# A change to a kernel

A Trainium2 kernel in raw Bass. Each change is traced through the code before it is run; then its result is given, and at the end why.

## The kernel

This version passes the check below. Parts that the changes do not touch are left out, as marked.

~~~python
import numpy as np
# ... lines 2 to 8 stand in the diff
    ACT = mybir.ActivationFunctionType
    AX = mybir.AxisListType.X
    P = 128
    D, N_ALL = x_t.shape
    T = gamma_t.shape[0]
    B = N_ALL // T
    NT = T // P
    HALF = T // 2
    NH, RPB = rpb_rev.shape
    DH = D // NH
    G = B * NH
    PARTS = 3
    E = b2_rows.shape[0] // PARTS
    HID = wide_pack.shape[0]
    MAXROW = 96
    RING = 4
    VC = 32
    FW = 2 * P
    CH = 512
# ... lines 28 to 33 left out
    ds = bass.ds
# ... lines 35 to 39 left out
    with ctx:
        def sb(name, shape, dt):
            return ctx.enter_context(nc.sbuf_tensor(name, shape, dt))
        def sem(name):
            return ctx.enter_context(nc.semaphore(name))
        gamma_sb = sb("gamma_sb", [P, NT, T], fp32)
        x_all = sb("x_all", [KX, N_ALL], fp32)
        tok_w = sb("tok_w", [D, tok_pack.shape[1]], fp32)
        A = D + 1
        wq_t, wk_t, wv_t = (tok_w[:, A * i:A * (i + 1)] for i in range(3))
        wo_s = tok_w[:, 3 * A:3 * A + D]
# ... lines 51 to 66 stand in the diff
        b2_rest = sb("b2_rest", [PARTS * E, D], fp32)
        b2_p = sb("b2_p", [P, PARTS, D], bf16)
        rpb_s = sb("rpb_s", [NH, RPB], fp32)
        f_diff = sb("f_diff", [NH, FW], fp32)
        f_rest = sb("f_rest", [NH, FW], fp32)
        f_p = sb("f_p", [NH, PARTS, FW], bf16)
# ... lines 73 to 75 left out
        pick = sb("pick", [P, E, HID], bf16)
        rank = sb("rank", [P, B * NT, E], fp32)
# ... lines 78 to 88 left out
        gated = sb("gated", [P, 4, HALF], fp32)
        ret_t = sb("ret_t", [P, HALF], fp32)
        y_s = sb("y_s", [P, NT, D], fp32)
        neg_s = sb("neg_s", [P, NT, D], fp32)
        h_all = sb("h_all", [P, B * NT, D], fp32)
# ... lines 94 to 103 left out
        hn_t = sb("hn_t", [D + 1, T], fp32)
# ... lines 105 to 107 left out
        qk_l = sb("qk_l", [P, T], bf16)
        v_pad = sb("v_pad", [P, NH, NT, VC], fp32)
        q_ring = sb("q_ring", [P, RING, T], bf16)
        k_ring = sb("k_ring", [P, RING, T], bf16)
        x_ring = sb("x_ring", [P, RING, PARTS, P], bf16)
        v_ring = sb("v_ring", [P, RING, NT, VC], fp32)
        probs = sb("probs", [P, 4, T], fp32)
        nmax = sb("nmax", [P, 2, NT], fp32)
        max_rest = sb("max_rest", [P, 2, NT], fp32)
        max_p = sb("max_p", [P, 2, PARTS, NT], bf16)
        max_t = sb("max_t", [PARTS * NT, P], bf16)
# ... lines 119 to 126 stand in the diff
        eq = sb("eq", [P, B * NT, E], fp32)
        hot1 = sb("hot1", [P, B * NT, E], fp32)
        hot2 = sb("hot2", [P, B * NT, E], fp32)
# ... lines 130 to 134 left out
        den = sb("den", [P, B * NT], fp32)
        w_top1 = sb("w_top1", [P, B * NT], fp32)
        w_top2 = sb("w_top2", [P, B * NT], fp32)
# ... lines 138 to 150 stand in the diff
        small_loaded = sem("small_loaded")
        aug_loaded = sem("aug_loaded")
        x_loaded = [sem(f"x_loaded{b}") for b in range(B)]
# ... lines 154 to 198 left out
        qk_stored = [sem(f"qk_stored{i}") for i in range(PARTS)]
# ... lines 200 to 213 left out
        o_turned = sem("o_turned")
        o_normed = sem("o_normed")
        wt_cleared = sem("wt_cleared")
# ... lines 217 to 227 stand in the diff
        lg_read = sem("lg_read")
        gap_ready = sem("gap_ready")
        e_gap_ready = sem("e_gap_ready")
# ... lines 231 to 234 left out
        hid_ready = [sem(f"hid_ready{i}") for i in range(2)]
# ... lines 236 to 238 left out
        ye_copied = sem("ye_copied")
        ffn_done = sem("ffn_done")
        half_added = sem("half_added")
        out_ready = sem("out_ready")
# ... lines 243 to 255 left out
        def _(sp):
            sp.dma_start(tok_w[:, :], tok_pack).then_inc(tok_w_loaded, 16)
            sp.dma_start(x_all[0:D, 0:T], x_t[:, 0:T]).then_inc(x_loaded[0], 16)
            gamma_v = gamma_t.rearrange("(s p) t -> p s t", p=P)
            sp.dma_start(gamma_sb[:, 0:2, :], gamma_v[:, 0:2, :]).then_inc(gamma_loaded[0], 16)
            sp.dma_start(wide_w[:, :], wide_pack).then_inc(wide_loaded, 16)
            sp.dma_start(gamma_sb[:, 2:4, :], gamma_v[:, 2:4, :]).then_inc(gamma_loaded[1], 16)
            sp.dma_start(x_all[0:D, T:2 * T], x_t[:, T:2 * T]).then_inc(x_loaded[1], 16)
            for i in range(2, NT // 2):
# ... lines 265 to 270 stand in the diff
                sp.dma_start(x_all[0:D, T * b:T * (b + 1)], x_t[:, T * b:T * (b + 1)]).then_inc(x_loaded[b], 16)
            for counter in (*exp_done, *pv_done, *o_copied, *max_turned, *out_stored):
                sp.sem_inc(counter, 1)
            sp.wait_ge(f_ready, 1)
            for b in range(B):
                sp.dma_start(f_scratch[NH * b:NH * b + NH, :, :], f_p[:, :, :]).then_inc(f_stored, 16)
            def load_head(g, u):
                rows = PARTS * DH
                keys = qk_scratch[ds(g, 1), 1, :, :, :].rearrange("o i d t -> o (i d) t")
                sp.dma_start(k_ring[0:PARTS * rows, u, :],
                             keys.to_broadcast([PARTS, rows, T])).then_inc(operands[u], 16)
                for i in range(PARTS):
                    q_i = qk_scratch[ds(g, 1), 0, i, :, :]
                    sp.dma_start(q_ring[rows * i:rows * (i + 1), u, :],
                                 q_i.to_broadcast([PARTS, DH, T])).then_inc(operands[u], 16)
# ... lines 286 to 289 left out
                sp.dma_start(v_ring[:, u, :, :],
                             v_scratch[ds(g, 1), :, :].rearrange("o p n -> (o p) n")).then_inc(values_loaded[u], 16)
            def send_max_rows(n, u):
                sp.wait_ge(max_copied, n + 1)
                sp.dma_start(q_ring[MAXROW:MAXROW + PARTS, u, :], max_t[:, :]).then_inc(max_rows[u], 16)
            for b in range(B):
# ... lines 296 to 299 left out
                sp.wait_ge(qk_h_ready, b + 1)
                store_parts(0, qk_h)
                sp.wait_ge(qk_m_ready, b + 1)
# ... lines 303 to 305 left out
                sp.wait_ge(v_pad_ready, b + 1)
                sp.dma_start(v_scratch[NH * b:NH * b + NH, :, :].rearrange("h p n -> p h n"),
                             v_pad[:, :, :, :].rearrange("p h m c -> p h (m c)")).then_inc(v_stored, 16)
                sp.wait_ge(qk_l_ready, b + 1)
                store_parts(2, qk_l)
                if b == 0:
                    for i in range(PARTS):
                        sp.wait_ge(qk_stored[i], 2 * 16)
                    sp.wait_ge(v_stored, 16)
                    sp.wait_ge(f_stored, 16 * B)
                    sp.wait_ge(pads_ready, 1)
                    for u in range(RING):
                        load_head(u, u)
            for i in range(PARTS):
                sp.wait_ge(qk_stored[i], 2 * 16 * B)
            sp.wait_ge(v_stored, 16 * B)
            def attend_sp(it, first, last):
                for u in range(RING):
                    if not (last and u == RING - 1):
                        send_max_rows(it * RING + (u + 1), (u + 1) % RING)
                    if not (first and u == 0) and not (last and u > 0):
                        sp.wait_ge(o_copied[(u - 1) % RING], it + (2 if u else 1))
                        load_head(it * RING + (u - 1 + RING), (u - 1) % RING)
            attend_sp(0, True, False)
# ... lines 330 to 335 stand in the diff
                    sp.dma_start(out_v[:, ds(c2 * (2 * CH // P) + i * (CH // P), CH // P), :],
                                 out_s[:, i, :, :]).then_inc(out_stored[i], 16)
            for i in range(2):
                sp.wait_ge(out_stored[i], 16 * (NCH // 2) + 1)
        @block.gpsimd
        def _(pool):
            seq = [0]
            def after(ins):
                seq[0] += 1
                ins.then_inc(pool_seq, 1)
                pool.wait_ge(pool_seq, seq[0])
            gp = nc.gpsimd
            def ones_where(m, base, pattern, mult):
                return gp.affine_select(out=m, in_=m, compare_op=ALU.not_equal, fill=1.0, base=base,
                                        pattern=pattern, channel_multiplier=mult)
            after(gp.memset(ident[:, :], 0.0))
            ones_where(ident[:, :], 0, [[-1, P]], 1).then_inc(ident_ready, 1)
            for m, value in ((f_diff[:, :], 0.0), (b2_p[:, :, :], 0.0), (q_ring[D:P, :, :], 0.0),
                             (k_ring[D:P, :, :], 0.0), (k_ring[MAXROW:MAXROW + PARTS, :, :], 1.0)):
# ... lines 355 to 361 stand in the diff
            pool.wait_ge(pads_ready, 1)
            for m in (ident_b[:, :], pick[:, :, :]):
                after(gp.memset(m, 0.0))
            after(ones_where(ident_b[:, :], 0, [[-1, P]], 1))
            after(ones_where(flip_b[:, :], 1 - P, [[1, P]], 1))
# ... lines 367 to 372 stand in the diff
                over, add = (inv_d, eps_s) if n < B else (inv_d2, eps2_s)
                pool.wait_ge(var_ready, n + 1)
                gp.tensor_tensor(varm[:, par, :], var[:, par, :], over[:, :], ALU.mult).then_inc(vare_ready, 1)
                pool.wait_ge(vare_ready, n * 2 + 1)
                gp.tensor_tensor(vare[:, par, :], varm[:, par, :], add[:, :], ALU.add).then_inc(vare_ready, 1)
                pool.wait_ge(vare_ready, n * 2 + 2)
                return gp.tensor_tensor(rstd[:, par, :], vare[:, par, :], half_pow[:, :], ALU.pow)
            for b in range(B):
                power(b).then_inc(rstd_ready, 1)
            def split_maxima(g2):
                for v in range(2):
# ... lines 384 to 391 left out
                    p0, p1, p2 = (max_p[:, v, i, :] for i in range(PARTS))
                    step(1, gp.tensor_tensor(p0, nmax[:, v, :], zeros[:, :], ALU.add))
                    step(2, gp.tensor_tensor(max_rest[:, v, :], nmax[:, v, :], p0, ALU.subtract))
                    step(3, gp.tensor_tensor(p1, max_rest[:, v, :], zeros[:, :], ALU.add))
                    gp.tensor_tensor(p2, max_rest[:, v, :], p1, ALU.subtract).then_inc(max_split, 1)
            split_maxima(0)
# ... lines 398 to 409 stand in the diff
            def square(n):
                act.wait_ge(xc_ready, n + 1)
                act.wait_ge(var_ready, n)
                A.activation(sq[:, :, :], xc[:, n % 2, :, :], ACT.Square).then_inc(sq_ready, 1)
            def flat(a, b, rows=P):
                return ps[0:rows, a:b, :].rearrange("p a n -> p (a n)")
            def leave_g(b):
# ... lines 417 to 419 left out
                A.activation(g_t[:, b % 2, :], flat(4, 6, KX), ACT.Copy).then_inc(g_copied, 1)
                act.wait_ge(vt_projected, b + 1)
                act.wait_ge(v_turned, b)
                A.activation(vt_s[:, :], ps[:, 6, :], ACT.Copy).then_inc(vt_copied, 1)
            def leave_v(b):
# ... lines 425 to 427 left out
                A.activation(v_s[:, b % 2, :, :].rearrange("p (j c) d -> p c j d", j=2),
                             ps[:, 7, :].rearrange("p (c j d) -> p c j d", j=2, d=D),
                             ACT.Copy).then_inc(v_copied, 1)
            act.wait_ge(folded, 1)
            act.wait_ge(w_cleared, 1)
            A.activation(wqk[0:D + 1, 0:D + 1], ps[0:D + 1, 3, 0:D + 1], ACT.Copy).then_inc(folded_copied, 1)
            A.activation(wvo[0:D + 1, :], ps[0:D + 1, 3, P:P + D], ACT.Copy).then_inc(folded_copied, 1)
            leave_g(0)
            leave_v(0)
            def max_rows_copy(turned, par, sent, sent_slot):
                act.wait_ge(max_turned[par], turned + 1)
                if sent is not None:
                    act.wait_ge(max_rows[sent_slot], sent)
                A.activation(max_t[:, :], max_ps, ACT.Copy).then_inc(max_copied, 1)
            for b in range(B + 1):
                for u in range(2 * NT):
                    n = b - 1
                    if u == 0 and b > 0:
                        act.wait_ge(tok_summed, b * 2 * NT)
                        act.wait_ge(y_turned, n)
                        A.activation(ret_t[:, :], ps[:, 3, :], ACT.Copy).then_inc(ret_copied, 1)
# ... lines 449 to 454 left out
                    if u == 10 and b > 0:
# ... lines 456 to 458 left out
                        A.activation(hn_t[0:D, :], flat(4, 6, D), ACT.Copy).then_inc(hn_t_copied, 1)
                    if u == 12 and b > 0:
# ... lines 461 to 463 left out
                        A.activation(qk_h[:, :], flat(6, 8), ACT.Identity,
                                     scale=qk_scale[:, 0:1]).then_inc(qk_h_ready, 1)
                        act.wait_ge(vv_done, b)
                        A.activation(vv_t[:, :], ps[:, 4, :], ACT.Copy).then_inc(vv_copied, 1)
                    if u == 13 and b > 0:
                        act.wait_ge(qk_r_ready, b)
                        act.wait_ge(qk_stored[1], n * 2 * 16)
                        A.activation(qk_m[:, :], qk_rest[:, :], ACT.Copy).then_inc(qk_m_ready, 1)
# ... lines 472 to 481 left out
            def output_copy(g, u):
                act.wait_ge(pv_done[3], g * (NT // 4) + 1)
                act.wait_ge(o_turned, g - 1)
                A.activation(o_t[:, :], ps[:, PVB, 0:2 * P], ACT.Copy).then_inc(o_copied[(u - 1) % RING], 1)
            def attend_act(it, first, last):
                for u in range(RING):
                    g = it * RING + u
                    for s in range(NT):
# ... lines 490 to 495 left out
                        if s == 1 and not (first and u == 0):
# ... lines 497 to 503 left out
            output_copy(G, 0)
            def logits_copy(h):
                act.wait_ge(routed, 2 * h + 2)
# ... lines 507 to 518 stand in the diff
                             ).then_inc(e_gap_ready, 1)
            def weights_copy(b):
                h, k = b // 2, b % 2
                act.wait_ge(w_turned, h + 1)
# ... lines 523 to 529 stand in the diff
            act.wait_ge(proj_done, B)
            A.activation(pt_s[:, :], ps[:, 2, :], ACT.Identity, bias=proj_b).then_inc(pt_copied, 1)
            xn_copy(B - 2)
            square(2 * B - 1)
            exp_gap(0)
            def leave_ye(n):
# ... lines 536 to 542 stand in the diff
                    for e2 in range(E // 2):
# ... lines 544 to 560 stand in the diff
                        weights_copy(b)
            experts_act(0, True)
            with act.Fori(1, NCH // 2) as c2:
                experts_act(c2, False)
            leave_ye(NCH - 1)
        @block.vector
        def _(dve):
            V = nc.vector
            def chain(counter, base):
                count = [0]
                def step(ins):
                    count[0] += 1
                    ins.then_inc(counter, 1)
                    dve.wait_ge(counter, base + count[0])
                return step
            V.memset(wqk[:, :], 0.0)
            V.memset(wvo[:, :], 0.0).then_inc(w_cleared, 1)
            V.memset(x_all[D:KX, 0:T], 1.0).then_inc(x_ones, 1)
# ... lines 579 to 583 left out
            for b in range(1, B):
                V.memset(x_all[D:KX, T * b:T * (b + 1)], 1.0).then_inc(x_ones, 1)
            for e in range(E):
                V.memset(rank[:, :, e:e + 1], float(E - e))
            def small_tables():
                dve.wait_ge(small_loaded, 2 * 16)
                dve.wait_ge(pads_ready, 1)
                step = chain(dve_seq, 0)
                step(V.tensor_scalar(f_diff[:, P:P + RPB], rpb_s[:, :], rpb_s[:, 0:1], None, ALU.subtract))
                step(V.tensor_copy(f_p[:, 0, :], f_diff[:, :]))
                step(V.tensor_tensor(f_rest[:, :], f_diff[:, :], f_p[:, 0, :], ALU.subtract))
                step(V.tensor_copy(f_p[:, 1, :], f_rest[:, :]))
                V.tensor_tensor(f_p[:, 2, :], f_rest[:, :], f_p[:, 1, :], ALU.subtract).then_inc(f_ready, 1)
                rows = slice(0, PARTS * E)
                step(V.tensor_copy(b2_p[rows, 0, :], b2_r[:, :]))
                step(V.tensor_tensor(b2_rest[:, :], b2_r[:, :], b2_p[rows, 0, :], ALU.subtract))
# ... lines 600 to 609 stand in the diff
                par = n % 2
                step = chain(norm_seq, 2 * n)
                step(V.tensor_reduce(mean[:, par, :], src, AX, ALU.add))
                step(V.tensor_scalar(nmean[:, par, :], mean[:, par, :], -1.0 / D, None, ALU.mult))
                V.tensor_tensor(xc[:, par, :, :], src, over_d(nmean[:, par, :]), ALU.add).then_inc(xc_ready, 1)
            def norm_var(n):
                dve.wait_ge(sq_ready, n + 1)
                V.tensor_reduce(var[:, n % 2, :], sq[:, :, :], AX, ALU.add).then_inc(var_ready, 1)
            def norm_scale(n):
                dve.wait_ge(rstd_ready, n + 1)
                dve.wait_ge(xc_ready, n + 1)
                if n >= B:
                    V.tensor_tensor(hn[:, n % 2, :, :].rearrange("p (c j) d -> p j c d", j=2),
# ... lines 623 to 625 left out
                                    ALU.mult).then_inc(hn_ready, 1)
                    return
                V.tensor_tensor(hn[:, n % 2, :, :], xc[:, n % 2, :, :], over_d(rstd[:, n % 2, :]),
                                ALU.mult).then_inc(hn_ready, 1)
# ... lines 630 to 634 left out
            first = 0
            for b in range(B + 1):
                n = b - 1
                for u in range(2 * NT):
                    if b < B:
# ... lines 640 to 645 left out
                        V.tensor_tensor(gated[:, at % 4, :], ps[:, at % 3, :],
                                        gamma_sb[:, s, HALF * j:HALF * (j + 1)], ALU.mult).then_inc(tok_gated, 1)
# ... lines 648 to 655 left out
                    if u == 3:
# ... lines 657 to 660 left out
                        V.tensor_tensor(y_s[:, :, :].rearrange("p (j c) d -> p c j d", j=2),
                                        ps[:, 7, :].rearrange("p (c j d) -> p c j d", j=2, d=D), bo_m,
                                        ALU.add).then_inc(y_read, 1)
                        dve.wait_ge(y_read, b)
                        V.tensor_scalar(neg_s[:, :, :], y_s[:, :, :], 0.0, alpha, ALU.min, ALU.mult).then_inc(y_seq, 1)
                    if u == 4:
                        dve.wait_ge(y_seq, b)
                        V.scalar_tensor_tensor(out=h_n, in0=y_s[:, :, :], scalar=0.0, in1=neg_s[:, :, :],
                                               op0=ALU.max, op1=ALU.add).then_inc(h_ready, 1)
# ... lines 670 to 675 left out
                    if u == 13:
                        dve.wait_ge(qk_h_ready, b)
                        dve.wait_ge(qk_m_ready, n)
                        V.scalar_tensor_tensor(out=qk_rest[:, :], in0=ps[:, 6:8, :].rearrange("p a n -> p (a n)"),
                                               scalar=qk_scale[:, 0:1], in1=qk_h[:, :], op0=ALU.mult,
                                               op1=ALU.subtract).then_inc(qk_r_ready, 1)
                    if u == 14:
# ... lines 683 to 685 left out
                        V.tensor_tensor(qk_l[:, :], qk_rest[:, :], qk_m[:, :], ALU.subtract).then_inc(qk_l_ready, 1)
            def normalize(n):
# ... lines 688 to 692 left out
                V.tensor_tensor(attn[:, :, ds(n * DH, DH)].rearrange("p (j c) d -> p c j d", c=2),
                                o_v[:, :, :, 0:DH], rec_v.to_broadcast([P, 2, NT // 2, DH]),
                                ALU.mult).then_inc(o_normed, 1)
# ... lines 696 to 698 left out
            def projection_copy(b):
                dve.wait_ge(proj_done, b + 1)
                V.tensor_scalar(pt_s[:, :], ps[:, 2, :], proj_b, None, ALU.add).then_inc(pt_copied, 1)
            def residual_center(b):
                h_b = h_all[:, NT * b:NT * (b + 1), :]
                dve.wait_ge(pt_turned, b + 1)
                V.tensor_tensor(h_b.rearrange("p (j c) d -> p c j d", j=2), h_b.rearrange("p (j c) d -> p c j d", j=2),
                                ps[:, 3, :].rearrange("p (c j d) -> p c j d", j=2, d=D),
                                ALU.add).then_inc(res_seq, 1)
                dve.wait_ge(res_seq, b + 1)
                norm_center(h_b, B + b)
            def square_var(b):
                par = (B + b) % 2
                dve.wait_ge(xc_ready, B + b + 1)
                V.tensor_tensor(sq[:, :, :], xc[:, par, :, :], xc[:, par, :, :], ALU.mult).then_inc(sq_ready, 1)
                norm_var(B + b)
# ... lines 715 to 727 stand in the diff
                      (3, 3): [(xn_affine, 0), (attention_copy, 2)], (3, 5): [(projection_copy, 2)],
                      (3, 6): [(scale, 1)], (3, 7): [(residual_center, 2)]}
            def attend_dve(it, first, last):
                for u in range(RING):
                    g = it * RING + u
                    for s in range(NT):
# ... lines 734 to 737 left out
                        if s == 5 and not (first and u == 0):
# ... lines 739 to 751 left out
            def tiles_e(m, h):
                return m[:, RT * h:RT * (h + 1), :]
            def over_e(m, h):
                return tiles(m, h).rearrange("p (m o) -> p m o", o=1).to_broadcast([P, RT, E])
            def first_of(logits, top, hot, h):
                step(V.tensor_reduce(tiles(top, h), tiles_e(logits, h), AX, ALU.max))
                step(V.tensor_tensor(tiles_e(eq, h), tiles_e(logits, h), over_e(top, h), ALU.is_equal))
                step(V.tensor_tensor(tiles_e(eq, h), tiles_e(eq, h), tiles_e(rank, h), ALU.mult))
                step(V.tensor_reduce(tiles(rk, h), tiles_e(eq, h), AX, ALU.max))
                step(V.tensor_tensor(tiles_e(hot, h), tiles_e(rank, h), over_e(rk, h), ALU.is_equal))
# ... lines 762 to 768 stand in the diff
                step(V.scalar_tensor_tensor(out=tiles_e(lg2, h), in0=tiles_e(hot1, h), scalar=LOWEST,
                                            in1=tiles_e(lg, h), op0=ALU.mult, op1=ALU.add))
                first_of(lg2, top2, hot2, h)
                V.tensor_tensor(tiles(gap, h), tiles(top2, h), tiles(top1, h), ALU.subtract).then_inc(gap_ready, 1)
            def route_weights(h):
                dve.wait_ge(e_gap_ready, h + 1)
                step(V.tensor_scalar(tiles(den, h), tiles(e_gap, h), 1.0, None, ALU.add))
                step(V.reciprocal(tiles(w_top1, h), tiles(den, h)))
                step(V.tensor_tensor(tiles(w_top2, h), tiles(w_top1, h), tiles(e_gap, h), ALU.mult))
                step(V.tensor_tensor(tiles_e(hot1, h), tiles_e(hot1, h), over_e(w_top1, h), ALU.mult))
                step(V.tensor_tensor(tiles_e(hot2, h), tiles_e(hot2, h), over_e(w_top2, h), ALU.mult))
                step(V.tensor_tensor(tiles_e(w_full, h), tiles_e(hot1, h), tiles_e(hot2, h), ALU.add))
            def route_parts(h):
# ... lines 782 to 786 left out
                V.tensor_tensor(p2, rest, p1, ALU.subtract).then_inc(w_split, 1)
            route_first(0)
# ... lines 789 to 791 left out
            route_second(0)
            route_weights(0)
            route_parts(0)
            norm_scale(2 * B - 1)
            def residual(n, i, stored):
                dve.wait_ge(ffn_done, n + 1)
# ... lines 798 to 808 stand in the diff
                    for e in range(E):
                        dve.wait_ge(hid_ready[(e // 2) % 2], n * 2 + (e // 4 + 1))
                        dve.wait_ge(spread_done, n * E + (e + 1))
                        if not (first and i == 0 and e < 4):
                            dve.wait_ge(down_done[e % 4], n * 2 + e // 4)
                        V.tensor_tensor(hid_w[:, e % 4, :], hid[:, (e // 2) % 2, CH * (e % 2):CH * (e % 2 + 1)],
                                        ps[:, 4 + e % 2, :], ALU.mult).then_inc(hid_scaled[e % 4], 1)
                        if first and (i, e) in ROUTE:
                            ROUTE[i, e](1)
                        if e == 3 and not (first and i == 0):
                            residual(n - 1, 1 - i, None if first else c2 * 16 + (1 if i else -15))
# ... lines 820 to 824 left out
        def _(pe):
            mm = nc.tensor.matmul
# ... lines 827 to 838 left out
            mm(ps[0:D + 1, 3, P:P + D], wv_t, wo_s, start=True, stop=True).then_inc(folded, 1)
# ... lines 840 to 862 left out
            def score(at):
# ... lines 864 to 869 left out
                mm(ps[:, at % 3, :], x_all[:, T * b + P * s:T * b + P * (s + 1)],
                   g_t[:, b % 2, HALF * j:HALF * (j + 1)], start=True, stop=True).then_inc(tok_scored, 1)
# ... lines 872 to 891 left out
            def turn_maxima(g, par):
                pe.wait_ge(max_split, g + 1)
                nc.tensor.transpose(max_ps, max_p[:, par, :, :].rearrange("p a m -> p (a m)"),
                                    ident_b[:, :]).then_inc(max_turned[par], 1)
            for at in range(2):
                score(at)
            first = 0
            for b in range(B + 1):
                n = b - 1
                for u in range(2 * NT):
# ... lines 902 to 923 left out
                    if u == 12 and b > 0:
                        if n == 0:
                            pe.wait_ge(aug_loaded, 16)
# ... lines 927 to 941 left out
                    for k in range(FIRST_SCORES.get(u, 0) if b == B else 0):
# ... lines 943 to 947 left out
                        if first % NT == 0:
                            pe.wait_ge(operands[first // NT], 16 * N_OPERANDS)
# ... lines 950 to 967 left out
            def values(it, g, m, u):
# ... lines 969 to 972 left out
                for j in range(4):
                    last = mm(ps[VC * j:VC * (j + 1), PVB, 0:2 * P], v_ring[:, u, m, :],
# ... lines 975 to 980 left out
                    last = nc.tensor.transpose(ps[:, MISC, P * c:P * (c + 1)], o_t[:, P * c:P * (c + 1)], ident[:, :])
                last.then_inc(o_turned, 1)
            def turn_attention(b):
# ... lines 984 to 989 stand in the diff
                                  attn[:, NT // 2 * j + c, D * b:D * (b + 1)], ident[:, :], start=True, stop=True)
                last.then_inc(ao_turned, 1)
            def project_attention(b):
                pe.wait_ge(ao_t_copied, b + 1)
                mm(ps[:, 2, :], proj2[:, :], ao_t[:, :], start=True, stop=True).then_inc(proj_done, 1)
            def turn_projection(b):
                pe.wait_ge(pt_copied, b + 1)
                pe.wait_ge(res_seq, b)
# ... lines 998 to 1015 stand in the diff
                turn_four(7 if h else 5, lg_t, lg_turned)
            def turn_weights(h):
                pe.wait_ge(w_split, h + 1)
                for m in range(NT):
                    last = nc.tensor.transpose(
                        ps[:, 7 if h else 6, :].bitcast(bf16)[0:2 * VC, P * m:P * (m + 1)],
# ... lines 1022 to 1076 left out
            def down(n, e):
                pe.wait_ge(hid_scaled[e % 4], n * 2 + (e // 4 + 1))
                mm(ps[D * (e % 2):D * (e % 2 + 1), 6, :], w2_s[:, e, :], hid_w[:, e % 4, :],
                   start=(e < 2), stop=(e >= E - 2)).then_inc(down_done[e % 4], 1)
            def down_bias(n):
                for k in range(PARTS):
                    mm(ps[0:D, 6, :], b2_p[:, k, :], wt_all[:, ds(n * CH, CH)],
                       start=False, stop=False)
            def finish(n, first):
                if not first:
                    pe.wait_ge(out_ready, n)
                pe.wait_ge(ye_copied, n + 1)
# ... lines 1089 to 1096 stand in the diff
                    n = c2 * 2 + i
                    start = first and i == 0
                    for e2 in range(E // 2):
                        if not (start and e2 < 2):
# ... lines 1101 to 1107 stand in the diff
                            turn_weights(0)
                            pe.wait_ge(w_t_copied, 1)
                        for e in (2 * e2, 2 * e2 + 1):
                            if not (start and e < 2):
                                pe.wait_ge(hid_scaled[(e - 2) % 4], n * 2 + (e + 2) // 4)
                            mm(ps[:, 4 + e % 2, :], pick[:, e, :], wt_all[:, ds(n * CH, CH)], start=True,
                               stop=True).then_inc(spread_done, 1)
                        for k in range(2):
                            if e2:
                                if e2 == 1 and k == 0 and start:
                                    pe.wait_ge(w_t_copied, 2)
                                if e2 == 1 and k == 0 and not start:
                                    pe.wait_ge(ye_copied, n)
                                down(n, 2 * e2 - 2 + k)
                            elif not start:
                                down(n - 1, E - 2 + k)
                        if e2 == 2:
# ... lines 1125 to 1134 stand in the diff
                                pe.wait_ge(lg_read, 2)
                            else:
                                pe.wait_ge(w_t_copied, B)
                            finish(n - 1, first and i == 1)
                        if first and i == 1 and e2 == 3:
                            pe.wait_ge(out_ready, 1)
# ... lines 1141 to 1147 left out
def kernel(**inputs):
# ... lines 1149 to 1153 left out
    att = lambda n: a["L0_attn_" + n]
    ffn = lambda n: a["L0_ffn_" + n]
    def aug(w, bias):
        return np.concatenate([w, bias.reshape(1, -1)], axis=0)
    def twice(w):
        return np.concatenate([w.reshape(w.shape[0], -1)] * 2, axis=0)
    w1 = ffn("W1")
    w2 = ffn("W2")
    arrays = {
        "x_t": x.reshape(-1, x.shape[-1]).T,
# ... lines 1164 to 1176 stand in the diff
    nc = bacc.Bacc("TRN2", target_bir_lowering=False, num_devices=1)
    feeds, args = {}, []
    for name, v in arrays.items():
        v = np.ascontiguousarray(v)
        feeds[name] = v
        args.append(nc.dram_tensor(name, v.shape, mybir.dt.from_np(v.dtype), kind="ExternalInput").ap())
    out = nc.dram_tensor("out", (x.size // x.shape[-1], x.shape[-1]), mybir.dt.float32, kind="ExternalOutput").ap()
    vit_tower_kernel(nc, *args, out)
    r = run_bass_kernel_spmd(nc, [feeds], core_ids=[0])
    return r.results[0]["out"].reshape(x.shape[0], x.shape[2], x.shape[3])
~~~

## The check

Each version is built for the chip and then run in the instruction-level simulator with its race detector on. The run must end, and the outputs must be finite and agree with the reference within bounds. A version can fail by a data race, a semaphore race, a deadlock, NaN or inf, wrong values, a read of memory that it has not written, or a refusal by the build. The simulator fills memory that was never written with NaN and refuses most reads of bytes that still belong to an earlier tile.

## Change 1, to the kernel above

~~~diff
--- before.py
+++ after.py
@@ -2,7 +2,7 @@
 import concourse.bass as bass
 from concourse import mybir
 from contextlib import ExitStack
-def vit_tower_kernel(nc, x_t, gamma_t, tok_pack, aug_pack, wide_pack, b2_rows, rpb_rev, out):
+def vit_tower_kernel(nc, x_t, gamma_t, tok_pack, aug_pack, up_pack, wide_pack, b2_rows, rpb_rev, out):
     fp32 = mybir.dt.float32
     bf16 = mybir.dt.bfloat16
     ALU = mybir.AluOpType
@@ -51,16 +51,18 @@
         aug_w = sb("aug_w", [D + 1, aug_pack.shape[1]], fp32)
         qk_w = aug_w[:, 0:2 * D]
         vv_w = aug_w[:, 2 * D:3 * D]
-        wr_a = aug_w[:, 3 * D:3 * D + E]
-        w1_a = aug_w[:, 3 * D + E:].rearrange("p (e h) -> p e h", e=E)
+        UPS = E * HID
+        up_w = sb("up_w", [P, UPS + VC], fp32)
+        up_p = sb("up_p", [P, PARTS, UPS + VC], bf16)
         wide_w = sb("wide_w", [P, wide_pack.shape[1]], fp32)
         w2_s = wide_w[:, 0:E * D].rearrange("p (e d) -> p e d", e=E)
         bo_b = wide_w[:, E * D:E * D + D]
         alpha = wide_w[:, E * D + D:E * D + D + 1]
         proj_s = wide_w[:, E * D + D + 1:E * D + 2 * D + 1]
         proj_b, gam_c, bet_c = (wide_w[:, E * D + 2 * D + i:E * D + 2 * D + i + 1] for i in (1, 2, 3))
+        br_b = wide_w[:, E * D + 2 * D + 4:E * D + 2 * D + 4 + E]
+        b1_s = wide_w[:, E * D + 2 * D + 4 + E:E * D + 2 * D + 4 + 2 * E]
         proj2 = sb("proj2", [P, P], fp32)
-        wr_pad = sb("wr_pad", [D + 1, VC], fp32)
         wqk = sb("wqk", [KX, KX], fp32)
         wvo = sb("wvo", [KX, D], fp32)
         b2_r = sb("b2_r", [PARTS * E, D], fp32)
@@ -119,8 +121,15 @@
         o_t = sb("o_t", [P, 2 * P], fp32)
         o_rec = sb("o_rec", [P, NT], fp32)
         attn = sb("attn", [P, NT, G * DH], fp32)
+        up_rest = attn[:, :, :].rearrange("p m d -> p (m d)")[:, 0:UPS + VC]
         ao_t = sb("ao_t", [P, HALF], fp32)
         pt_s = sb("pt_s", [P, HALF], fp32)
+        x_parts = gated[:, 0:PARTS, :].rearrange("p a n -> p (a n)").bitcast(bf16).rearrange(
+            "p (k i n) -> p k i n", k=2, i=PARTS)
+        dve_rest = gated[:, PARTS, :]
+        late = v_pad[:, :, :, :].rearrange("p h m c -> p (h m c)")
+        xf = late[:, 0:2 * HALF].rearrange("p (k n) -> p k n", k=2)
+        xf_rest = late[:, 2 * HALF:3 * HALF]
         lg_t = sb("lg_t", [P, HALF], fp32)
         lg = sb("lg", [P, B * NT, E], fp32)
         lg2 = sb("lg2", [P, B * NT, E], fp32)
@@ -138,13 +147,14 @@
         w_full = sb("w_full", [P, B * NT, E], fp32)
         w_rest = sb("w_rest", [P, B * NT, E], fp32)
         w_p = sb("w_p", [P, 2, NT, 2, VC], bf16)
-        xn_all = gamma_sb[0:D + 1, 0:N_ALL // T, :].rearrange("p b t -> p (b t)")
+        x1_all = gamma_sb[:, 0:N_ALL // (2 * T), :].rearrange("p b t -> p (b t)").bitcast(bf16)
+        x2_all = gamma_sb[:, NT // 4:NT // 4 + N_ALL // (2 * T), :].rearrange("p b t -> p (b t)").bitcast(bf16)
         wt_all = gamma_sb[:, NT // 2:NT // 2 + N_ALL // (2 * T), :].rearrange("p b t -> p (b t)").bitcast(bf16)
         hid = probs[:, 0:2, :]
         hid_w = probs[:, 2:4, :].rearrange("p a (b n) -> p (a b) n", n=CH)
-        ye_t = sb("ye_t", [P, CH], fp32)
-        out_half = sb("out_half", [P, CH // P, D], fp32)
-        out_s = sb("out_s", [P, 2, CH // P, D], fp32)
+        ye_t = late[:, 3 * HALF:3 * HALF + CH]
+        out_half = y_s[:, 0:CH // P, :]
+        out_s = neg_s[:, :, :].rearrange("p (k m) d -> p k m d", k=2)
         ps = ctx.enter_context(nc.psum_tensor("ps", [P, 8, 512], fp32))
         tok_w_loaded = sem("tok_w_loaded")
         wide_loaded = sem("wide_loaded")
@@ -217,11 +227,17 @@
         ao_turned = sem("ao_turned")
         ao_t_copied = sem("ao_t_copied")
         weights_padded = sem("weights_padded")
+        up_loaded = sem("up_loaded")
+        up_seq = sem("up_seq")
+        up_split = sem("up_split")
+        part_seq = sem("part_seq")
+        x_split = sem("x_split")
+        x_placed = sem("x_placed")
         proj_done = sem("proj_done")
         pt_copied = sem("pt_copied")
         pt_turned = sem("pt_turned")
         xn_turned = sem("xn_turned")
-        xn_ready = sem("xn_ready")
+        xf_ready = sem("xf_ready")
         routed = sem("routed")
         lg_t_copied = sem("lg_t_copied")
         lg_turned = sem("lg_turned")
@@ -265,6 +281,7 @@
                 sp.dma_start(gamma_sb[:, 2 * i:2 * i + 2, :], gamma_v[:, 2 * i:2 * i + 2, :]
                              ).then_inc(gamma_loaded[i], 16)
             sp.dma_start(aug_w[:, :], aug_pack).then_inc(aug_loaded, 16)
+            sp.dma_start(up_w[:, 0:UPS + E], up_pack).then_inc(up_loaded, 16)
             sp.dma_start(rpb_s[:, :], rpb_rev).then_inc(small_loaded, 16)
             sp.dma_start(b2_r[:, :], b2_rows).then_inc(small_loaded, 16)
             for b in range(2, B):
@@ -330,6 +347,13 @@
             with sp.Fori(1, G // RING - 1) as it:
                 attend_sp(it, False, False)
             attend_sp(G // RING - 1, False, True)
+            for b in range(B):
+                sp.wait_ge(x_split, b + 1)
+                for j in range(2):
+                    cols = slice(T * b + HALF * j, T * b + HALF * (j + 1))
+                    for to, half, i in ((x1_all, 0, 0), (x1_all, 1, 1), (x2_all, 0, 2), (x2_all, 1, 0)):
+                        sp.dma_start(to[D * half:D * (half + 1), cols],
+                                     x_parts[D * j:D * (j + 1), b % 2, i, :]).then_inc(x_placed, 16)
             with sp.Fori(0, NCH // 2) as c2:
                 for i in range(2):
                     sp.wait_ge(out_ready, c2 * 2 + (i + 1))
@@ -355,7 +379,7 @@
                 after(gp.memset(m, value))
             after(gp.memset(v_pad[:, :, :, :], 0.0))
             after(gp.memset(v_pad[:, :, :, DH:DH + 1], 1.0))
-            for m, value in ((hn_t[D:D + 1, :], 1.0), (proj2[:, :], 0.0), (wr_pad[:, :], 0.0),
+            for m, value in ((hn_t[D:D + 1, :], 1.0), (proj2[:, :], 0.0), (up_w[:, UPS + E:], 0.0),
                              (w_p[:, :, :, :, :], 0.0)):
                 after(gp.memset(m, value))
             gp.memset(flip_b[:, :], 0.0).then_inc(pads_ready, 1)
@@ -367,6 +391,13 @@
             for i in range(PARTS):
                 after(ones_where(pick[:, :, :], -E * i, [[-1, E], [0, HID]], 1))
             gp.memset(ones_done[:, :], 0.0).then_inc(consts_ready, 1)
+            pool.wait_ge(up_loaded, 16)
+            after(gp.tensor_copy(up_p[:, 0, :], up_w[:, :]))
+            after(gp.tensor_tensor(up_rest, up_w[:, :], up_p[:, 0, :], ALU.subtract))
+            after(gp.tensor_copy(up_p[:, 1, :], up_rest))
+            after(gp.tensor_copy(up_p[0:D, 2, :], up_p[0:D, 0, :]))
+            gp.tensor_tensor(up_p[D:P, 2, :], up_rest[D:P, :], up_p[D:P, 1, :], ALU.subtract).then_inc(up_split, 1)
+            pool.wait_ge(up_split, 1)
             pool.wait_ge(tables_ready, 1)
             def power(n):
                 par = n % 2
@@ -398,12 +429,17 @@
             pool.wait_ge(h_ready, B)
             gp.memset(wt_all, 0.0).then_inc(wt_cleared, 1)
             pool.wait_ge(wt_cleared, 1)
-            gp.memset(xn_all[D:D + 1, :], 1.0).then_inc(wt_cleared, 1)
-            pool.wait_ge(wt_cleared, 2)
             with pool.Fori(1, G // 2) as g2:
                 split_maxima(g2)
             for b in range(B):
                 power(B + b).then_inc(rstd_ready, 1)
+            for b in range(2, B):
+                x0, x1, x2 = (x_parts[:, b % 2, i, :] for i in range(PARTS))
+                pool.wait_ge(xf_ready, b + 1)
+                after(gp.tensor_tensor(xf_rest, xf[:, b % 2, :], x0, ALU.subtract))
+                after(gp.tensor_copy(x1, xf_rest))
+                gp.tensor_tensor(x2, xf_rest, x1, ALU.subtract).then_inc(x_split, 1)
+                pool.wait_ge(x_split, b + 1)
         @block.scalar
         def _(act):
             A = nc.scalar
@@ -507,12 +543,13 @@
                 act.wait_ge(lg_turned, h)
                 A.activation(lg_t[:, :], ps[:, 7 if h else 4, :], ACT.Copy).then_inc(lg_t_copied, 1)
             def xn_copy(b):
+                src = ps[:, 7 if b == B - 1 else 1, :]
                 act.wait_ge(xn_turned, b + 1)
-                for j in range(2):
-                    rows = slice(D * j, D * (j + 1))
-                    last = A.activation(xn_all[0:D, T * b + HALF * j:T * b + HALF * (j + 1)], ps[rows, 7 if b == B - 1 else 1, :],
-                                        ACT.Identity, scale=gam_c[0:D, :], bias=bet_c[0:D, :])
-                last.then_inc(xn_ready, 1)
+                act.wait_ge(x_split, b - 1)
+                act.wait_ge(x_placed, (b - 1) * 8 * 16)
+                A.activation(xf[:, b % 2, :], src, ACT.Identity, scale=gam_c, bias=bet_c)
+                A.activation(x_parts[:, b % 2, 0, :], src, ACT.Identity, scale=gam_c, bias=bet_c
+                             ).then_inc(xf_ready, 1)
             def exp_gap(h):
                 act.wait_ge(gap_ready, h + 1)
                 A.activation(e_gap[:, RT * h:RT * (h + 1)], gap[:, RT * h:RT * (h + 1)], ACT.Exp
@@ -523,7 +560,7 @@
                 A.activation(wt_all[0:PARTS * E, T * b:T * (b + 1)],
                              ps[:, 7 if h else 6, :].bitcast(bf16)[VC * k:VC * k + PARTS * E, 0:T],
                              ACT.Copy).then_inc(w_t_copied, 1)
-            act.wait_ge(wt_cleared, 2)
+            act.wait_ge(wt_cleared, 1)
             act.wait_ge(ao_turned, B)
             A.activation(ao_t[:, :], ps[:, 0, :], ACT.Copy).then_inc(ao_t_copied, 1)
             logits_copy(0)
@@ -536,7 +573,7 @@
                 for k in (2, 3):
                     act.wait_ge(down_done[k], n * 2 + 2)
                 act.wait_ge(ffn_done, n)
-                A.activation(ye_t[:, :], ps[:, 6, :], ACT.Copy).then_inc(ye_copied, 1)
+                A.activation(ye_t, ps[:, 6, :], ACT.Copy).then_inc(ye_copied, 1)
             def experts_act(c2, first):
                 for i in range(2):
                     n = c2 * 2 + i
@@ -544,17 +581,19 @@
                         act.wait_ge(up_done, n * (E // 2) + (e2 + 1))
                         if not (first and i == 0 and e2 < 2):
                             act.wait_ge(hid_scaled[(2 * e2 - 3) % 4], n * 2 + e2 // 2)
-                        A.activation(hid[:, e2 % 2, :], flat(2 * (e2 % 2), 2 * (e2 % 2) + 2),
-                                     ACT.Gelu).then_inc(hid_ready[e2 % 2], 1)
+                        for k in range(2):
+                            last = A.activation(hid[:, e2 % 2, CH * k:CH * (k + 1)], ps[:, 2 * (e2 % 2) + k, :],
+                                                ACT.Gelu, bias=b1_s[:, 2 * e2 + k:2 * e2 + k + 1])
+                        last.then_inc(hid_ready[e2 % 2], 1)
                         if e2 == 0 and not (first and i == 0):
                             leave_ye(n - 1)
                         if first and i == 0 and e2 == 1:
                             for b in range(2):
                                 weights_copy(b)
                             xn_copy(B - 1)
-                        if first and i == 0 and e2 == 2:
+                        if first and i == 0 and e2 == 3:
                             logits_copy(1)
-                        if first and i == 1 and e2 == 0:
+                        if first and i == 1 and e2 == 2:
                             exp_gap(1)
                 if first:
                     for b in range(2, B):
@@ -600,10 +639,9 @@
                 step(V.tensor_copy(b2_p[rows, 1, :], b2_rest[:, :]))
                 V.tensor_tensor(b2_p[rows, 2, :], b2_rest[:, :], b2_p[rows, 1, :], ALU.subtract).then_inc(b2_ready, 1)
                 dve.wait_ge(wide_loaded, 16)
-                dve.wait_ge(aug_loaded, 16)
                 for j in range(2):
-                    V.tensor_copy(proj2[D * j:D * (j + 1), D * j:D * (j + 1)], proj_s[D * j:D * (j + 1), :])
-                V.tensor_copy(wr_pad[:, 0:E], wr_a).then_inc(weights_padded, 1)
+                    last = V.tensor_copy(proj2[D * j:D * (j + 1), D * j:D * (j + 1)], proj_s[D * j:D * (j + 1), :])
+                last.then_inc(weights_padded, 1)
             def over_d(m):
                 return m.rearrange("p (m o) -> p m o", o=1).to_broadcast([P, NT, D])
             def norm_center(src, n):
@@ -715,13 +753,16 @@
             def scale(b):
                 norm_scale(B + b)
             def xn_affine(b):
-                dve.wait_ge(wt_cleared, 2)
+                par = b % 2
+                part = chain(part_seq, 3 * b)
                 dve.wait_ge(xn_turned, b + 1)
-                for j in range(2):
-                    rows = slice(D * j, D * (j + 1))
-                    last = V.tensor_scalar(xn_all[0:D, T * b + HALF * j:T * b + HALF * (j + 1)], ps[rows, 1, :],
-                                           gam_c[0:D, :], bet_c[0:D, :], ALU.mult, ALU.add)
-                last.then_inc(xn_ready, 1)
+                V.tensor_scalar(xf[:, par, :], ps[:, 1, :], gam_c, bet_c, ALU.mult, ALU.add).then_inc(xf_ready, 1)
+                dve.wait_ge(xf_ready, b + 1)
+                part(V.tensor_copy(x_parts[:, par, 0, :], xf[:, par, :]))
+                part(V.tensor_tensor(dve_rest, xf[:, par, :], x_parts[:, par, 0, :], ALU.subtract))
+                part(V.tensor_copy(x_parts[:, par, 1, :], dve_rest))
+                V.tensor_tensor(x_parts[:, par, 2, :], dve_rest, x_parts[:, par, 1, :],
+                                ALU.subtract).then_inc(x_split, 1)
             WITHIN = {(2, 0): [(attention_copy, 0)], (2, 1): [(projection_copy, 0)], (2, 3): [(residual_center, 0)],
                       (2, 4): [(attention_copy, 1), (square_var, 0)], (2, 6): [(projection_copy, 1)],
                       (3, 0): [(residual_center, 1)], (3, 1): [(scale, 0), (square_var, 1)],
@@ -762,7 +803,9 @@
             def route_first(h):
                 dve.wait_ge(lg_turned, h + 1)
                 lg_v = ps[:, 7 if h else 5, :].rearrange("p (c t x) -> p c t x", t=4, x=VC)[:, :, :, 0:E]
-                V.tensor_copy(tiles_e(lg, h).rearrange("p (t c) e -> p c t e", t=4), lg_v).then_inc(lg_read, 1)
+                br_v = br_b.rearrange("p (c t e) -> p c t e", c=1, t=1).to_broadcast([P, NT // 2, 4, E])
+                V.tensor_tensor(tiles_e(lg, h).rearrange("p (t c) e -> p c t e", t=4), lg_v, br_v,
+                                ALU.add).then_inc(lg_read, 1)
                 dve.wait_ge(lg_read, h + 1)
                 first_of(lg, top1, hot1, h)
             def route_second(h):
@@ -798,11 +841,11 @@
                 if stored is not None:
                     dve.wait_ge(out_stored[i], stored)
                 ye_v = ps[:, 7, :].rearrange("p (m k d) -> p k m d", k=2, d=D)
-                V.tensor_tensor(out_half[:, :, :], ye_v[:, 0], h_all[:, ds(n * (CH // P), CH // P), :],
+                V.tensor_tensor(out_half, ye_v[:, 0], h_all[:, ds(n * (CH // P), CH // P), :],
                                 ALU.add).then_inc(half_added, 1)
                 dve.wait_ge(half_added, n + 1)
-                V.tensor_tensor(out_s[:, i, :, :], ye_v[:, 1], out_half[:, :, :], ALU.add).then_inc(out_ready, 1)
-            ROUTE = {(0, 5): route_first, (0, 7): route_second, (1, 1): route_weights, (1, 2): route_parts}
+                V.tensor_tensor(out_s[:, i, :, :], ye_v[:, 1], out_half, ALU.add).then_inc(out_ready, 1)
+            ROUTE = {(1, 1): route_first, (1, 3): route_second, (1, 4): route_weights, (1, 5): route_parts}
             def experts_dve(c2, first):
                 for i in range(2):
                     n = c2 * 2 + i
@@ -984,6 +1027,7 @@
                 if b == 0:
                     for i in range(2):
                         pe.wait_ge(s1_reduced[i], G * NT // 2)
+                    pe.wait_ge(weights_padded, 1)
                 for c in range(NT // 2):
                     for j in range(2):
                         last = mm(ps[D * j:D * (j + 1), 0, P * c:P * (c + 1)],
@@ -998,18 +1042,23 @@
                 turn_four(3, pt_s, pt_turned)
             def turn_norm(b):
                 pe.wait_ge(hn_ready, B + b + 1)
-                pe.wait_ge(xn_ready, b)
+                pe.wait_ge(xf_ready, b)
                 for c in range(NT // 2):
                     last = nc.tensor.transpose(ps[:, 7 if b == B - 1 else 1, P * c:P * (c + 1)],
                                                hn[:, b % 2, 2 * c:2 * c + 2, :].rearrange("p m d -> p (m d)"),
                                                ident[:, :])
                 last.then_inc(xn_turned, 1)
             def logits(b):
-                pe.wait_ge(xn_ready, b + 1 if b < 2 else B)
-                for j in range(2):
-                    t = 2 * (b % 2) + j
-                    last = mm(ps[VC * t:VC * (t + 1), 7 if b >= 2 else 4, :], wr_pad[:, :],
-                              xn_all[:, T * b + HALF * j:T * b + HALF * (j + 1)], start=True, stop=True)
+                pe.wait_ge(x_placed, (b + 1) * 8 * 16)
+                pe.wait_ge(up_split, 1)
+                if b >= 2:
+                    pe.wait_ge(xf_ready, B)
+                for k in range(PARTS):
+                    for j in range(2):
+                        t = 2 * (b % 2) + j
+                        last = mm(ps[VC * t:VC * (t + 1), 7 if b >= 2 else 4, :], up_p[:, k, UPS:],
+                                  (x2_all if k == 2 else x1_all)[:, T * b + HALF * j:T * b + HALF * (j + 1)],
+                                  start=(k == 0), stop=(k == PARTS - 1))
                 last.then_inc(routed, 1)
             def turn_logits(h):
                 pe.wait_ge(lg_t_copied, h + 1)
@@ -1089,8 +1138,10 @@
                 turn_four(7, ye_t, ffn_done)
             def up(n, e2):
                 for k in range(2):
-                    last = mm(ps[:, 2 * (e2 % 2) + k, :], w1_a[:, 2 * e2 + k, :], xn_all[:, ds(n * CH, CH)],
-                              start=True, stop=True)
+                    for i in range(PARTS):
+                        last = mm(ps[:, 2 * (e2 % 2) + k, :], up_p[:, i, HID * (2 * e2 + k):HID * (2 * e2 + k + 1)],
+                                  (x2_all if i == 2 else x1_all)[:, ds(n * CH, CH)], start=(i == 0),
+                                  stop=(i == PARTS - 1))
                 last.then_inc(up_done, 1)
             def experts_pe(c2, first):
                 for i in range(2):
@@ -1101,7 +1152,7 @@
                             pe.wait_ge(hid_ready[e2 % 2], n * 2 + e2 // 2)
                             up(n, e2)
                         if start and e2 == 0:
-                            pe.wait_ge(xn_ready, B - 1)
+                            pe.wait_ge(xf_ready, B - 1)
                             up(n, 0)
                             pe.wait_ge(res_seq, B)
                             up(n, 1)
@@ -1125,10 +1176,10 @@
                             down_bias(n)
                         if start and e2 == 0:
                             turn_norm(B - 1)
-                        if start and e2 == 1:
+                        if start and e2 == 3:
                             for b in range(2, B):
                                 logits(b)
-                        if start and e2 == 2:
+                        if first and i == 1 and e2 == 0:
                             turn_logits(1)
                         if e2 == 1 and not start:
                             if first:
@@ -1164,13 +1215,15 @@
         "gamma_t": tok("d_gamma_batched").T,
         "tok_pack": np.concatenate([aug(tok("Wq"), tok("bq")).T, aug(tok("Wk"), tok("bk")).T,
                                     aug(tok("Wv"), tok("bv")).T, tok("Wo")], axis=1),
-        "aug_pack": np.concatenate([aug(att("qkv_w"), att("qkv_b")), aug(ffn("Wr"), ffn("br")),
-                                    aug(w1.transpose(1, 0, 2).reshape(w1.shape[1], -1), ffn("b1"))], axis=1),
+        "aug_pack": aug(att("qkv_w"), att("qkv_b")),
+        "up_pack": twice(np.concatenate([w1.transpose(1, 0, 2).reshape(w1.shape[1], -1), ffn("Wr")], axis=1)),
         "wide_pack": np.concatenate([w2.transpose(1, 0, 2).reshape(w2.shape[1], -1),
                                      np.broadcast_to(tok("bo"), (w2.shape[1], tok("bo").size)),
                                      np.broadcast_to(tok("prelu_a").reshape(1, 1), (w2.shape[1], 1)),
                                      twice(att("proj_w")), twice(att("proj_b")), twice(ffn("gamma")),
-                                     twice(ffn("beta"))], axis=1),
+                                     twice(ffn("beta")),
+                                     np.broadcast_to(ffn("br"), (w2.shape[1], ffn("br").size)),
+                                     ffn("b1").reshape(w1.shape[0], -1).T], axis=1),
         "b2_rows": np.concatenate([ffn("b2")] * 3, axis=0),
         "rpb_rev": att("rpb_table").T[:, ::-1],
     }
~~~

### Trace

1. The diff in order.
 - Signature, `up_pack`; `up_w`, `up_p` replace `w1_a`, `wr_a`, `wr_pad`; `br_b`, `b1_s` join `wide_w`.
 - `up_rest` aliases `attn`; `x_parts` and `dve_rest` alias `gated`; `xf`, `xf_rest`, `ye_t` alias `v_pad`; `x1_all`, `x2_all` take `gamma_sb` slabs 0-1 and 2-3; `out_half`, `out_s` alias `y_s`, `neg_s`.
 - Semaphores `up_loaded`, `up_seq`, `up_split`, `part_seq`, `x_split`, `x_placed`, `xf_ready` are new.
 - SP loads `up_w` and copies x parts, 8 DMAs a batch, all on `x_placed`.
 - Pool splits the weights and batches 2 and 3; the ones row goes.
 - ACT: `xn_copy`, per-expert Gelu bias, `ye_t`, moved `logits_copy(1)` and `exp_gap(1)`.
 - DVE: `weights_padded`, `xn_affine`, `route_first` bias, `ROUTE` moved.
 - PE: `logits`, `up` in three terms, moved `logits` and `turn_logits(1)`. Host packs change.

2. Sizes. The code uses `u == 14` inside `range(2 * NT)` and `D * j` pairs, consistent with NT=8, T=1024, HALF=512, D=64, B=4, NH=8, VC=32. `late` then holds 8·8·32 = 2048 words, and `ye_t` ends at 1536+512 = 2048. `x_parts` fills 3·512 fp32 words as 2·3·512 bf16. `neg_s` gives 512 = 2·4·64 words. With E=8, HID=128, `up_rest` is 1056 of `attn`'s 2048 words. Slabs 0-1, 2-3 and 4-5 of `gamma_sb` are disjoint. New tiles add 10560 B per partition, plus 64 B in `wide_w`; `aug_w`, `wr_pad` and three output tiles return about 9.4 KB. Growth is small.

3. Is the arithmetic right? Term 0 pairs [w0;w0] with [x0;x1], term 1 pairs [w1;w1] with the same, and term 2 pairs [w0;w2] with [x2;x0]. The six largest products each appear once. SP sends part 0 to `x1_all` half 0, part 1 to half 1, part 2 to `x2_all` half 0, part 0 to half 1, which matches. `b1_s` is [HID, E], one column per expert, and `br_b` spreads over tokens on the free axis. Values hold.

4. Do the interleaved `logits` groups clear each other's bits? For b=2, j=0,1 write partitions 0-31 and 32-63; b=3 writes 64-95 and 96-127. The Trainium skill's PSUM page gives a zero region of bank by quadrant, so each `start` touches only its own quadrant. Closed.

5. Does `up_rest` collide with `attn`? Pool reaches `up_split` and waits on it before `power(0)`, whose `rstd_ready` DVE needs before attention. Pad columns of `up_w` are zeroed by Pool itself and the rest waits for `up_loaded` 16. Closed. `proj2` is now announced by the second copy and PE waits `weights_padded` before projection. PE waits `aug_loaded` by itself, so DVE's removed wait costs nothing.

6. Does `xf` overwrite `v_pad` while DMAs read it? SP waits `v_stored` 16·B before the later head loads that attention needs, and `xn_affine(0)` sits in attention's tail. The order is transitive. `gated` was consumed by PE through `tok_summed`.

7. Could the moved routing deadlock? PE issues `logits(2)`, `logits(3)` at i=0, e2=3; they need x parts from ACT's `xn_copy(3)` at e2=1, then Pool, then SP. ACT's `logits_copy(1)` follows Gelu e2=3, whose `up` is already issued. PE's `turn_logits(1)` comes at i=1, e2=0, and DVE's `route_first(1)` after (1,1). PE's `lg_read` 2 wait at i=1, e2=1 is met by that. `route_second` at (1,3) precedes `exp_gap(1)` after Gelu (1,2), and DVE's `route_weights` at (1,4) needs Gelu (1,2) anyway. No cycle in the printed lines. SP leaves its last `attend_sp` after the max rows of the last head, so it can serve `x_split`.

8. Bank 7: `turn_norm(3)` writes it, ACT reads it and raises `xf_ready` to 4, and `logits` for b≥2 waits `xf_ready` B. `finish(0)` waits `lg_read` 2. Banks 0-1 for `up(0,0)` wait `xf_ready` 3. Closed.

9. Are the increments of `x_split` from two engines ordered? DVE makes 1 and 2, Pool 3 and 4. Pool's third follows `xf_ready` 3, from ACT's `xn_copy(2)`, which follows `logits_copy(0)` waiting `routed` 2. That needs `x_placed` 256, hence `x_split` 2. Ordered. The same chain covers ACT's reuse waits of 128 and 256 for slots 0 and 1.

10. Can different DMAs meet an `x_placed` wait? Each batch adds 8·16 = 128. `logits(2)` waits `(b + 1) * 8 * 16` = 384. SP issues batch 2 at `x_split` 3 and then waits only `x_split` 4. Pool raises that after `xf_ready` 4, from `xn_copy(3)`, which waits `x_placed` just `(3-1)*128` = 256. Nothing holds batch 3 until batch 2 has landed, nor until PE has passed 384.

11. So sixteen DMAs, 256 of increments, can be in flight past 256, and 384 may be reached by part of batch 2 plus part of batch 3. The Trainium skill's DMA page states that completion is not FIFO per issuing engine and that two DMAs in flight on one semaphore can fill each other's count. Does the extra `xf_ready` B wait close it? It orders ACT's writes, not batch 2's landing. It stays open: `logits(2)` may read columns 2048-3071 of `x1_all` before their copy lands. `logits(3)` waits the full 512 and is sound.

12. Batches 0 and 1 have the same form at `logits(0)`'s 128. It closes if PE issues `logits(0)` before `turn_norm(1)`, and that order is left out. The other stores use a semaphore per part (`qk_stored[i]`) or per slot (`out_stored[i]`), whose waits gate the next issue.

13. Weighing: arithmetic, aliases, banks and routing order hold. The one open place is the 384 wait, met by increments of two unordered batches. In practice batch 2 would usually have landed, so values would likely be right; a detector that asks which increments can meet the wait would likely report it. A tool that takes one queue's DMAs as ordered would let it pass. The forecast is a semaphore race on `x_placed`.

Verdict before the run: it fails with a semaphore race (chance of passing: 42 in 100).

### Result

The version failed with a semaphore race.

~~~text
SemaphoreRace: SP (I-372) increments semaphore 202:x_placed from 128 to 144 and is not ordered after PE (I-4911)'s wait for it >= 128, which can be met by SP (I-363) (incremented it to 16), SP (I-364) (incremented it to 32), SP (I-365) (incremented it to 48), SP (I-366) (incremented it to 64), SP (I-367) (incremented it to 80), SP (I-368) (incremented it to 96), SP (I-369) (incremented it to 112), SP (I-370) (incremented it to 128) and also by SP (I-364) (incremented it to 32), SP (I-365) (incremented it to 48), SP (I-366) (incremented it to 64), SP (I-367) (incremented it to 80), SP (I-368) (incremented it to 96), SP (I-369) (incremented it to 112), SP (I-370) (incremented it to 128) and this update: on hardware the wait may pass after either.
~~~

## Trying a fix

Step 12 left this open. PE I-4911 is `logits(0)`'s wait for 128. Batch 0 supplies it through I-363 to I-370, but batch 1's I-372 can replace I-363's 16. Steps 10 and 11 find the same fault at 384. Separate counters for adjacent batches are needed.

~~~diff
--- before.py
+++ after.py
@@ -233,5 +233,5 @@
         part_seq = sem("part_seq")
         x_split = sem("x_split")
-        x_placed = sem("x_placed")
+        x_placed = [sem(f"x_placed{i}") for i in range(2)]
         proj_done = sem("proj_done")
         pt_copied = sem("pt_copied")
@@ -354,5 +354,5 @@
                     for to, half, i in ((x1_all, 0, 0), (x1_all, 1, 1), (x2_all, 0, 2), (x2_all, 1, 0)):
                         sp.dma_start(to[D * half:D * (half + 1), cols],
-                                     x_parts[D * j:D * (j + 1), b % 2, i, :]).then_inc(x_placed, 16)
+                                     x_parts[D * j:D * (j + 1), b % 2, i, :]).then_inc(x_placed[b % 2], 16)
             with sp.Fori(0, NCH // 2) as c2:
                 for i in range(2):
@@ -547,5 +547,5 @@
                 act.wait_ge(xn_turned, b + 1)
                 act.wait_ge(x_split, b - 1)
-                act.wait_ge(x_placed, (b - 1) * 8 * 16)
+                act.wait_ge(x_placed[b % 2], (b // 2) * 8 * 16)
                 A.activation(xf[:, b % 2, :], src, ACT.Identity, scale=gam_c, bias=bet_c)
                 A.activation(x_parts[:, b % 2, 0, :], src, ACT.Identity, scale=gam_c, bias=bet_c
@@ -1050,5 +1050,5 @@
                 last.then_inc(xn_turned, 1)
             def logits(b):
-                pe.wait_ge(x_placed, (b + 1) * 8 * 16)
+                pe.wait_ge(x_placed[b % 2], (b // 2 + 1) * 8 * 16)
                 pe.wait_ge(up_split, 1)
                 if b >= 2:
~~~

Each parity receives 128 per batch. ACT waits for the earlier batch of its slot before raising `xf_ready`, which leads through Pool's `x_split` to SP's next DMAs on that counter. Those increments therefore follow all counted ones. One semaphore is added, likely within the 256 on the core, of which some are reserved. The moved routing waits and some of the new aliases remain untested by the stopped run, so a hidden second fault is the main risk. Chance of passing: 77 in 100.

The patched version passed the check.

The patched version passed; it was not run on a chip. The pass bears out that separate counters for adjacent batches remove the race. The try's "Separate counters for adjacent batches are needed" is too strong: an SP wait for one batch's full count before it issues the next would order the increments as well. The two parity counters cure the fault: a batch reuses its counter only after ACT's wait for that slot's earlier batch, so no new wait is added. The patch costs one more semaphore and gives up no overlap. The run does not test the 128 and 384 waits of PE separately.

## Why change 1 failed

The deciding rule is in the Trainium skill's DMA page: completion is not FIFO per issuing engine, and DMAs in flight on one semaphore can fill each other's count. Before the change, DVE and ACT wrote `xn_all` themselves and raised `xn_ready`, so no DMA stood before `logits`.

On a chip, by that page, PE may read `x1_all` or `x2_all` columns before their copy lands. No chip run shows it (not run).

The trace in hindsight. The mechanism was right, but it was pinned on another pair. Steps 10 and 11 decided it, on the 384 wait of `logits(2)`; the message names the 128 wait of `logits(0)`. Step 12 had that pair and left it open on an unprinted PE order; the result settles that this order does not protect it. Step 13, "The one open place is the 384 wait", is false: 128 was open too. Step 12, "The other stores use a semaphore per part", is false: `v_stored` and `f_stored` are single. The 384 race was not reported, but the code has the same form, and the patched version removes it by `x_placed[b % 2]`. Sizes in step 2 assume shapes that are not printed. Step 13's guess that batch 2 would usually have landed is not run.

To carry over. When several batches of DMAs raise one semaphore and a consumer waits for a middle multiple, check that the next batch's increments are ordered after that wait, or else after the increments of the batches that the wait counts; either order is enough. The same issuing queue does not supply that order.
